# A change to a kernel

A Trainium2 kernel in raw Bass. Each change is traced through the code before it is run; then its result is given, and at the end why.

## The inputs

From the reference program:

~~~python
kernel_name = 'mk_early_fusion_d1_tok_img512_r4_22b54b'
~~~

The reference program's inputs, by name, type and shape:

~~~text
x: float32 [8, 3, 112, 112]
txt: float32 [8, 128, 128]
L0_tok_W_patch: float32 [768, 128]
L0_tok_b_patch: float32 [128]
L0_tok_pos_embed: float32 [1, 49, 128]
L0_tok_W_coord: float32 [128, 8]
L0_tok_b_coord: float32 [8]
L0_tok_W_spinor: float32 [128, 4]
L0_tok_b_spinor: float32 [4]
L0_tok_W_embed: float32 [8, 128]
L0_tok_b_embed: float32 [128]
L0_tok_ln_gamma: float32 [128]
L0_tok_ln_beta: float32 [128]
L0_tok_W_out: float32 [128, 128]
L0_tok_b_out: float32 [128]
L0_attn_W_qkv: float32 [128, 384]
L0_attn_b_qkv: float32 [384]
L0_attn_W_out: float32 [128, 128]
L0_attn_b_out: float32 [128]
L0_attn_decay_logits: float32 [8]
L0_attn_ln_g: float32 [128]
L0_attn_ln_b: float32 [128]
L0_ffn_attn_w: float32 [128, 1]
L0_ffn_attn_b: float32 [1]
L0_ffn_gate_w: float32 [128, 8]
L0_ffn_gate_b: float32 [8]
L0_ffn_w1: float32 [8, 128, 512]
L0_ffn_b1: float32 [8, 512]
L0_ffn_w2: float32 [8, 512, 128]
L0_ffn_b2: float32 [8, 128]
~~~

## The kernel

This version passes the check below. Parts that the changes do not touch are left out, as marked.

~~~python
from contextlib import ExitStack
import numpy as np
import concourse.bass as bass
from concourse import mybir
F32 = mybir.dt.float32
BF16 = mybir.dt.bfloat16
I32 = mybir.dt.int32
U32 = mybir.dt.uint32
ALU = mybir.AluOpType
ACT = mybir.ActivationFunctionType
AX_X = mybir.AxisListType.X
BATCH, CHANNELS, IMAGE, PATCH = 8, 3, 112, 16
GRID = IMAGE // PATCH
PATCHES = GRID * GRID
PATCH_DIM = CHANNELS * PATCH * PATCH
PATCH_CHUNKS = PATCH_DIM // 128
TEXT = 128
D = 128
COORDS, SPINOR = 8, 4
SPINOR_AT = 32
SEQ = PATCHES + TEXT
COLS = BATCH * SEQ
TOK_COLS = BATCH * PATCHES
TOK_HALF = TOK_COLS // 2
SPLIT = PATCH_CHUNKS // 2
HEADS = 8
HEAD = D // HEADS
EXPERTS, HIDDEN, TOP = 8, 512, 2
HID_CHUNKS = HIDDEN // 128
EPS = 1e-5
PER = 2
GROUPS = BATCH // PER
GC = PER * SEQ
BANK = 512
TILE = PER * PATCHES
TEXT_COLS = PER * TEXT
LO = 128
HI = SEQ - LO
PAIR_COLS = 2 * SEQ + 2 * HI
UNITS = BATCH * TOP
WARM_UPS = 8
LATE_GROUPS = (1, 2, 3)
MATS = [("center", D), ("coord_spinor", SPINOR_AT + SPINOR), ("embed", D), ("pos", PATCHES), ("head_mask", HEADS),
        ("tok_out", D), ("qkv", 3 * D), ("attn_out", D), ("gate", EXPERTS), ("bias_v", D), ("bias_gate", EXPERTS),
        ("block_ones", D), ("causal", LO), ("diag", BATCH * TOP), ("ones_mean", D), ("spinor_sum", D),
        ("causal_hi", HI), ("position", SEQ)]
VECS = ["b_patch", "b_coord_spinor", "b_embed", "tok_gamma", "tok_beta", "b_tok_out", "b_q", "b_k", "b_attn_out",
        "decay", "attn_gamma", "attn_beta", "pool_w", "pool_b"]
EARLY = 5
AT = {}
for _name, _n in MATS[:EARLY] + [(_v, 1) for _v in VECS] + MATS[EARLY:]:
    AT[_name] = (sum(n for _, n in AT.values()), _n)
PARAM_COLS = sum(n for _, n in AT.values())
EARLY_COLS = AT["tok_out"][0]
MID_COLS = AT["attn_out"][0]
LOADED_COLS = AT["ones_mean"][0]
CHAINS = ((0,), (1,), (2, 3))
CODES = SPINOR_AT + SPINOR
MS = D + SPINOR
W1_AT, W2_AT, B1_AT, B2_AT = 0, HIDDEN, 2 * HIDDEN, 2 * HIDDEN + HID_CHUNKS
EXPERT_COLS = B2_AT + 1
def build(nc, patches, text, w_patch, params, experts, out):
    ctx = ExitStack()
    with ctx:
        def sb(name, shape, dt=F32):
            return ctx.enter_context(nc.sbuf_tensor(name, shape, dt))
        def sem(name):
            return ctx.enter_context(nc.semaphore(name))
        prm = sb("prm", [128, LOADED_COLS])
        patch_in = sb("patch_in", [128, 2, PATCH_CHUNKS, TOK_HALF])
        patch_w = sb("patch_w", [128, PATCH_CHUNKS, D])
        expert_w = sb("expert_w", [128, EXPERTS, EXPERT_COLS])
        x_tok = sb("x_tok", [128, 2, TOK_HALF])
        ident = sb("ident", [128, 128])
        mean_tab = sb("mean_tab", [128, 128])
        code_rows = sb("code_rows", [CODES, 128])
        w_codes = sb("w_codes", [128, MS])
# ... lines 78 to 157 left out
        ps = ctx.enter_context(nc.psum_tensor("ps", [128, 8 * BANK], F32))
        def P(name):
            at, n = AT[name]
            return prm[:, at:at + n]
        def bank(k, n=GC, rows=slice(0, 128), at=0):
            return ps[rows, k * BANK + at:k * BANK + at + n]
        def gcols(t, g):
            return t[:, g * GC:(g + 1) * GC]
        def bcols(t, b):
            return t[:, b * SEQ:(b + 1) * SEQ]
        def rcols(t, b):
            return t[:, bass.ds(b * SEQ, SEQ)]
        VALUE, AV, POST_X, POST_Y = range(4, 8)
        ROW = 32
        PAIRS = HEADS // 2
        HIGH_AT = 2 * SEQ
        def row_group(j):
            return slice(ROW * j, ROW * j + ROW)
        def score_banks(n):
            two = ps[:, 2 * n * BANK:(2 * n + 2) * BANK].rearrange("p (k c) -> p k c", k=2)
            return two[:, :, 0:PAIR_COLS]
        HID_BANKS = ((0, 1), (2, 3), (AV, POST_X))
        OUT_BANKS = (VALUE, POST_Y)
        GATE_AT = PER * SEQ
        SPREAD_AT = GATE_AT + EXPERTS
        GATE_BANKS = (VALUE, 3, VALUE, VALUE)
        SPREAD_BANKS = (3, POST_Y, AV, AV)
        GATES_AT = (GATE_AT, GATE_AT, GATE_AT, SPREAD_AT)
        SPREADS_AT = (SPREAD_AT, SPREAD_AT, SPREAD_AT, SPREAD_AT + 2 * PER * TOP)
        def post_x(g):
            return (POST_X, POST_Y, POST_X, VALUE)[g]
        def out_var_bank(g):
            return 0 if g in (1, 2) else post_y(g)
        def post_y(g):
            return (POST_Y, POST_X, POST_Y, AV)[g]
        CHAIN_BANKS = ((0, 1), (2, 3), (VALUE, AV))
        SETUP_BANK = AV
        TEXT_BANKS = (POST_X, POST_Y, POST_X, POST_Y)
        QK_BANKS = ((0, 1), (POST_X, POST_Y), (POST_X, POST_Y), (POST_X, POST_Y))
        def by_batch(t, g):
            return t[:, g * GC:(g + 1) * GC].rearrange("p (b l) -> p b l", b=PER)
        def pairs_of_half(t, a):
            return t[:, a * BATCH // 2 * TEXT:(a + 1) * BATCH // 2 * TEXT].rearrange("p (b l) -> p b l", l=TEXT)
        def text_of(t, g):
            return by_batch(t, g)[:, :, PATCHES:SEQ]
        def dense(t, g):
            return t[:, g * TEXT_COLS:(g + 1) * TEXT_COLS]
        def pairs_of(flat):
            return flat.rearrange("p (b l) -> p b l", b=PER)
        def images_of(t, k):
            first, n = CHAINS[k][0], len(CHAINS[k]) * PER
            return t[:, :].rearrange("p (b l) -> p b l", b=BATCH)[:, PER * first:PER * first + n, 0:PATCHES]
        def tiles_of(t, k):
            return t[:, CHAINS[k][0]:CHAINS[k][-1] + 1, :]
        def tiles_before(k):
            return CHAINS[k][0]
        def tiles_through(k):
            return CHAINS[k][-1] + 1
        def chain_of(g):
            return g if g < 2 else 2
        def x_tile(t):
            return x_tok[:, t // 2, (t % 2) * TILE:(t % 2 + 1) * TILE]
        def rows_place(k, which, i, n=D, width=D, at=0):
            return bank(CHAIN_BANKS[k][which], n, slice(0, TILE), at=i * width + at)
        def cols_place(k, which, i):
            return bank(CHAIN_BANKS[k][which], TILE, at=i * TILE)
        def cols_of_chain(k, which):
            return bank(CHAIN_BANKS[k][which], len(CHAINS[k]) * TILE)
        def text_bank(g, at=0):
            return bank(TEXT_BANKS[g], TEXT_COLS, at=at)
        def group_decay(t):
            return t[:, :].unsqueeze(1).to_broadcast([128, PER, SEQ])
        def hid_set(u):
            return u if u < 2 else (u - 2) % 3
        def last_in_set(u):
            return u - 2 if u < 4 else u - 3
        def hid_place(u, c):
            return bank(HID_BANKS[hid_set(u)][c // 2], SEQ, at=(c % 2) * SEQ)
        def out_place(u):
            if u < 2:
                return bank(POST_Y, SEQ, at=u * SEQ)
            return bank(OUT_BANKS[u % 2], SEQ)
        patch_w_loaded = [sem(f"patch_w_loaded{n}") for n in range(2)]
# ... lines 241 to 276 left out
        tokens_turned = sem("tokens_turned")
        xn_image_ready = sem("xn_image_ready")
        image_beta_ready = sem("image_beta_ready")
        masks_ready = sem("masks_ready")
        pair_mask_ready = sem("pair_mask_ready")
# ... lines 282 to 302 left out
        text_rstd_ready = sem("text_rstd_ready")
        text_normed = sem("text_normed")
        q_done = [sem(f"q_done{n}") for n in range(4)]
        q_parts_ready = [sem(f"q_parts_ready{n}") for n in range(4)]
# ... lines 307 to 377 left out
        def _(pool):
# ... lines 379 to 395 left out
            def decay_keys(g):
                pool.wait_ge(decay_ready, 2)
                pool.wait_ge(k_elu_ready[g], 1)
                nc.gpsimd.tensor_tensor(by_batch(k_dec, g), by_batch(k_seq, g), group_decay(decay_k),
                                        ALU.mult).then_inc(k_dec_ready[g], 1)
            def multiply_sums(g):
                pool.wait_ge(q_elu_ready[g], 1)
                pool.wait_ge(k_sum_ready, PER * (g + 1))
                nc.gpsimd.tensor_tensor(gcols(qk_sum, g), gcols(q_seq, g), gcols(k_sum, g),
                                        ALU.mult).then_inc(qk_sum_ready, 1)
            def add_beta(g):
                pool.wait_ge(text_loaded[g // 2], 16)
                nc.gpsimd.tensor_scalar(text_of(h_beta, g), pairs_of(dense(h_text, g)), P("attn_beta"), None,
                                        ALU.add).then_inc(h_beta_ready, 1)
# ... lines 410 to 439 left out
            def late_exponent(g):
                pool.wait_ge(gates_shifted, g - LATE_GROUPS[0] + 1)
                nc.gpsimd.tensor_tensor(gl[:, g, 2, :], euler[:], gl[:, g, 4, :], ALU.pow).then_inc(gate_exp_ready, 1)
            def fetch(u):
                if u >= 8:
                    pool.wait_ge(eo_ready, u - 7)
                elif u >= 4:
                    pool.wait_ge(copy_scores_done, BATCH)
                e = pool.value_load(expert_of[0:1, u:u + 1], min_val=0, max_val=EXPERTS - 1)
                nc.gpsimd.tensor_copy(w_fix[u % 8], expert_w[:, bass.ds(e, 1), :].rearrange("p a n -> p (a n)"))\
                    .then_inc(w_fixed, 1)
# ... lines 451 to 466 left out
        def _(act):
# ... lines 468 to 486 left out
            def token_weights():
                act.wait_ge(tok_weights_done, 1)
                nc.scalar.activation(w_tokens[:], bank(SETUP_BANK, D), ACT.Identity).then_inc(tok_weights_ready, 1)
                nc.scalar.activation(b_tokens[:], bank(SETUP_BANK, D, slice(0, TILE), at=D), ACT.Identity)\
                    .then_inc(tok_weights_ready, 1)
            def square_text(g):
                act.wait_ge(text_centered, g + 1)
                nc.scalar.activation(dense(sq1, g), text_bank(g), ACT.Square).then_inc(text_squared, 1)
            def rstd_text(g):
                act.wait_ge(text_var_done, g + 1)
                nc.scalar.activation(dense(sq1, g), text_bank(g, TEXT_COLS), ACT.Ln, bias=eps_col[:, 0:1])\
                    .then_inc(text_log, 1)
                act.wait_ge(text_log, g + 1)
                nc.scalar.activation(dense(rstd1, g), dense(sq1, g), ACT.Exp, scale=-0.5)\
                    .then_inc(text_rstd_ready, 1)
            def spinor_square(k):
                act.wait_ge(codes_done, k + 1)
                for i, t in enumerate(CHAINS[k]):
                    nc.scalar.activation(spinor_sq[:, t, :], rows_place(k, 1, i, SPINOR, MS, at=D), ACT.Square,
                                         accum_out=k0[:, t:t + 1]).then_inc(k0_ready, 1)
            def keep_enh_cols(k):
                act.wait_ge(enh_turned, k + 1)
                nc.scalar.activation(tiles_of(enh_cols, k).rearrange("p n c -> p (n c)"), cols_of_chain(k, 0),
                                     ACT.Identity).then_inc(enh_cols_ready, 1)
            def enh_rstd(k):
                two = slice(tiles_before(k), tiles_through(k))
                act.wait_ge(enh_stats_ready, tiles_through(k))
                nc.scalar.activation(tok_rstd[:, 0, 0, two], tok_stats[:, 0, two, 1], ACT.Ln, bias=eps_col[0:TILE, 0:1])\
                    .then_inc(enh_log, 1)
                act.wait_ge(enh_log, k + 1)
                nc.scalar.activation(tok_rstd[:, 0, 1, two], tok_rstd[:, 0, 0, two], ACT.Exp, scale=-0.5)\
                    .then_inc(enh_rstd_ready, 1)
            def h_rstd(k):
                two = slice(tiles_before(k), tiles_through(k))
                act.wait_ge(h_stats_ready, tiles_through(k))
                nc.scalar.activation(tok_rstd[:, 1, 0, two], tok_stats[:, 1, two, 1], ACT.Ln, bias=eps_col[0:TILE, 0:1])\
                    .then_inc(h_log, 1)
                act.wait_ge(h_log, k + 1)
                nc.scalar.activation(tok_rstd[:, 1, 1, two], tok_rstd[:, 1, 0, two], ACT.Exp, scale=-0.5)\
                    .then_inc(h_rstd_ready, 1)
            def image_beta(k):
                act.wait_ge(h_turned, k + 1)
                nc.scalar.activation(images_of(h_beta, k), cols_of_chain(k, 1).rearrange("p (b l) -> p b l", l=PATCHES),
                                     ACT.Identity, bias=P("attn_beta")).then_inc(image_beta_ready, 1)
            def q_parts(g):
                act.wait_ge(q_done[g], 1)
                nc.scalar.activation(gcols(q_exp, g), bank(QK_BANKS[g][0]), ACT.Exp, bias=P("b_q"))\
                    .then_inc(q_parts_ready[g], 1)
                nc.scalar.activation(gcols(q_seq, g), bank(QK_BANKS[g][0]), ACT.Relu, bias=P("b_q"))\
                    .then_inc(q_parts_ready[g], 1)
            def k_parts(g):
                act.wait_ge(k_done[g], 1)
                nc.scalar.activation(gcols(k_exp, g), bank(QK_BANKS[g][1]), ACT.Exp, bias=P("b_k"))\
                    .then_inc(k_parts_ready[g], 1)
                nc.scalar.activation(gcols(k_seq, g), bank(QK_BANKS[g][1]), ACT.Relu, bias=P("b_k"))\
                    .then_inc(k_parts_ready[g], 1)
            decays()
            token_weights()
            square_text(0)
            spinor_square(0)
            spinor_square(1)
            square_text(1)
            keep_enh_cols(0)
            enh_rstd(0)
            keep_enh_cols(1)
            enh_rstd(1)
            rstd_text(0)
            h_rstd(0)
            h_rstd(1)
            rstd_text(1)
            image_beta(0)
            image_beta(1)
            q_parts(0)
            spinor_square(2)
            k_parts(0)
            keep_enh_cols(2)
            enh_rstd(2)
            q_parts(1)
            h_rstd(2)
            k_parts(1)
            def copy_late(b):
                act.wait_ge(copy_scores_done, b + 1)
                nc.scalar.activation(s_all[b % 2][:, 2:4, :], score_banks(1), ACT.Identity).then_inc(copied, 1)
            def den_reciprocal(g):
                act.wait_ge(den_done, g + 1)
                nc.scalar.activation(den_log[g % 2][:], bank(VALUE), ACT.Ln, bias=eps_col[:, 1:2],
                                     scale=float(HEAD) ** -0.5)\
                    .then_inc(den_log_ready, 1)
                act.wait_ge(den_log_ready, g + 1)
                nc.scalar.activation(gcols(rden, g), den_log[g % 2][:], ACT.Exp, scale=-1.0)\
                    .then_inc(rden_ready, 1)
            def square_out(g):
                act.wait_ge(out_done, g + 1)
                nc.scalar.activation(sq2[:, g % 2, :], bank(post_x(g)), ACT.Square, bias=out_stat[:, 3:4])\
                    .then_inc(out_squared, 1)
            def rstd_out(g):
                act.wait_ge(out_var_done, g + 1)
                nc.scalar.activation(sq2[:, g % 2, :], bank(out_var_bank(g)), ACT.Ln, bias=eps_col[:, 0:1])\
                    .then_inc(out_log, 1)
                act.wait_ge(out_log, g + 1)
                nc.scalar.activation(rstd2[:, g % 2, :], sq2[:, g % 2, :], ACT.Exp, scale=-0.5)\
                    .then_inc(out_rstd_ready, 1)
            def square_h1(g):
                act.wait_ge(h1_centered, g + 1)
                nc.scalar.activation(sq2[:, g % 2, :], bank(post_y(g)), ACT.Square).then_inc(h1_squared, 1)
            def rstd_h1(g):
                act.wait_ge(h1_var_done, g + 1)
                nc.scalar.activation(sq2[:, g % 2, :], bank(post_x(g)), ACT.Ln, bias=eps_col[:, 0:1])\
                    .then_inc(h1_log, 1)
                act.wait_ge(h1_log, g + 1)
                nc.scalar.activation(rstd2[:, g % 2, :], sq2[:, g % 2, :], ACT.Exp, scale=-0.5)\
                    .then_inc(h1_rstd_ready, 1)
            def exp_pool(g):
                act.wait_ge(score_bias_ready, g + 1)
                for b in (PER * g, PER * g + 1):
                    nc.scalar.activation(bcols(pool_exp, b), bank(post_x(g), SEQ, at=(b % PER) * SEQ), ACT.Exp,
                                         bias=score_bias[:, b:b + 1], accum_out=exp_sum[:, b:b + 1])\
                        .then_inc(pool_exp_ready, 1)
            def gelu_hidden(u):
                if u >= 3:
                    act.wait_ge(down_done, u - 2)
                for c in range(HID_CHUNKS):
                    if c % 2 == 0:
                        act.wait_ge(up_done, u * 2 + (c // 2 + 1))
                    nc.scalar.activation(hid[u % 3][:, c, :], hid_place(u, c), ACT.Gelu,
                                         bias=w_fix[u % 8][:, B1_AT + c:B1_AT + c + 1]).then_inc(hid_ready, 1)
            def exp_gate(g):
                act.wait_ge(gate_shift_ready, g + 1)
                nc.scalar.activation(gl[:, g, 2, :], gl[:, g, 0, :], ACT.Exp, bias=gl[:, g, 1, 0:1],
                                     accum_out=gl[:, g, 1, 1:2]).then_inc(gate_exp_ready, 1)
            image_beta(2)
            copy_late(0)
            square_text(2)
            square_text(3)
            rstd_text(2)
            copy_late(1)
            rstd_text(3)
            den_reciprocal(0)
            q_parts(2)
            k_parts(2)
            copy_late(2)
            den_reciprocal(1)
            q_parts(3)
            k_parts(3)
            copy_late(3)
            square_out(0)
            rstd_out(0)
            copy_late(4)
            den_reciprocal(2)
            square_h1(0)
            rstd_h1(0)
# ... lines 638 to 664 left out
            def gelu_out(u):
                act.wait_ge(down_done, max(u + 1, 2))
                if u >= 2:
                    act.wait_ge(acc_ready, u - 1)
                nc.scalar.activation(eo[u % 2], out_place(u), ACT.Gelu,
                                     bias=w_fix[u % 8][:, B2_AT:B2_AT + 1]).then_inc(eo_ready, 1)
# ... lines 671 to 676 left out
        def _(dve):
# ... lines 678 to 697 left out
            def code_weights():
                dve.wait_ge(code_rows_done, 1)
                dve.tensor_copy(code_rows[:], bank(SETUP_BANK, 128, slice(0, CODES))).then_inc(code_rows_ready, 1)
                dve.tensor_tensor(manifold_col[:], P("b_embed"), bank(SETUP_BANK, 1, at=D), ALU.add)\
                    .then_inc(code_rows_ready, 1)
                dve.wait_ge(code_rows_ready, 2)
                dve.tensor_scalar(manifold_bias[:], ones[:, 0:TILE], manifold_col[:], None, ALU.mult)\
                    .then_inc(manifold_bias_ready, 1)
            def keep_code_weights():
                dve.wait_ge(w_codes_done, 1)
                dve.tensor_copy(w_codes[:, 0:D], bank(SETUP_BANK, D)).then_inc(w_codes_ready, 1)
            def token_gamma():
                dve.wait_ge(mid_params_loaded, 16)
                dve.tensor_scalar(w_gamma[:], P("tok_out"), P("tok_gamma"), None, ALU.mult).then_inc(w_gamma_ready, 1)
            def projection_weights():
                dve.wait_ge(params_loaded, 16)
                dve.reduce_sum(out_stat[:, 0:1], P("attn_out"), axis=AX_X).then_inc(w_out_step, 1)
                dve.tensor_scalar(pool_w128[:], ones[:, 0:128], P("pool_w"), None, ALU.mult).then_inc(w_out_step, 1)
                dve.wait_ge(w_out_step, 2)
                dve.tensor_scalar(out_stat[:, 1:2], out_stat[:, 0:1], 1.0 / D, None, ALU.mult)\
                    .then_inc(w_out_step, 1)
                dve.wait_ge(w_out_step, 3)
                dve.tensor_scalar(w_out_c[:], P("attn_out"), out_stat[:, 1:2], None, ALU.subtract)\
                    .then_inc(w_out_step, 1)
            def decay_tables():
                dve.wait_ge(decay_ready, 2)
                dve.wait_ge(pair_mask_ready, 1)
                for r in range(2):
                    dve.tensor_scalar(decay_pair[:, r, :], decay_q[:], pair_mask[:, r:r + 1], float(HEAD) ** -0.5,
                                      ALU.mult, ALU.mult).then_inc(pair_decay_ready, 1)
            def projection_bias():
                dve.wait_ge(v_done, 1)
                dve.tensor_tensor(out_stat[:, 3:4], P("b_attn_out"), bank(VALUE, 1, at=2 * D), ALU.subtract)\
                    .then_inc(w_out_step, 1)
            def add_positions(t):
                a, i = t // 2, t % 2
                dve.wait_ge(embed_done, a + 1)
                dve.scalar_tensor_tensor(out=pairs_of(x_tile(t)), in0=pairs_of(bank(VALUE, TILE, at=i * TILE)),
                                         scalar=P("b_patch"),
                                         in1=P("pos").unsqueeze(1).to_broadcast([128, PER, PATCHES]),
                                         op0=ALU.add, op1=ALU.add).then_inc(x_ready, 1)
            def keep_x_rows(k):
                n = len(CHAINS[k])
                dve.wait_ge(x_split, k + 1)
                dve.tensor_copy(tiles_of(x_rows, k).rearrange("p n c -> p (n c)"),
                                bank(CHAIN_BANKS[k][0], n * D, slice(0, TILE))).then_inc(x_kept, 1)
            def enhance(k):
                dve.wait_ge(x_kept, k + 1)
                for i, t in enumerate(CHAINS[k]):
                    dve.wait_ge(k0_ready, tiles_through(k))
                    dve.scalar_tensor_tensor(out=enh_rows[:, t, :], in0=rows_place(k, 1, i, D, MS), scalar=k0[:, t:t + 1],
                                             in1=x_rows[:, t, :], op0=ALU.mult, op1=ALU.add).then_inc(enh_ready, 1)
            def enh_stats(k):
                for t in CHAINS[k]:
                    dve.wait_ge(enh_ready, t + 1)
                    dve.bn_stats(tok_sums[:, 0, t, :], enh_rows[:, t, :]).then_inc(enh_summed, 1)
                for t in CHAINS[k]:
                    dve.wait_ge(enh_summed, t + 1)
                    dve.bn_aggr(tok_stats[:, 0, t, :], tok_sums[:, 0, t, :]).then_inc(enh_stats_ready, 1)
            def tokens(k):
                if k == 0:
                    dve.wait_ge(tok_weights_ready, 2)
                dve.wait_ge(enh_rstd_ready, k + 1)
                dve.wait_ge(tokens_done, k + 1)
                for i, t in enumerate(CHAINS[k]):
                    dve.scalar_tensor_tensor(out=h_rows[:, t, :], in0=rows_place(k, 1, i), scalar=tok_rstd[:, 0, 1, t:t + 1],
                                             in1=b_tokens[:], op0=ALU.mult, op1=ALU.add).then_inc(h_rows_ready, 1)
            def h_stats(k):
                for t in CHAINS[k]:
                    dve.wait_ge(h_rows_ready, t + 1)
                    dve.bn_stats(tok_sums[:, 1, t, :], h_rows[:, t, :]).then_inc(h_summed, 1)
                for t in CHAINS[k]:
                    dve.wait_ge(h_summed, t + 1)
                    dve.bn_aggr(tok_stats[:, 1, t, :], tok_sums[:, 1, t, :]).then_inc(h_stats_ready, 1)
            def normalize_tokens(k):
                dve.wait_ge(h_rstd_ready, k + 1)
                for t in CHAINS[k]:
                    dve.tensor_scalar(x_rows[:, t, :], h_rows[:, t, :], tok_stats[:, 1, t, 0:1], tok_rstd[:, 1, 1, t:t + 1],
                                      ALU.subtract, ALU.mult).then_inc(tokens_normed, 1)
            def keep_image(k):
                dve.wait_ge(tokens_turned, k + 1)
                dve.tensor_copy(images_of(xn, k), cols_of_chain(k, 0).rearrange("p (b l) -> p b l", l=PATCHES))\
                    .then_inc(xn_image_ready, 1)
            def normalize_text(g):
                dve.wait_ge(text_rstd_ready, g + 1)
                dve.tensor_tensor(text_of(xn, g), pairs_of(text_bank(g)), pairs_of(dense(rstd1, g)),
                                  ALU.mult).then_inc(text_normed, 1)
            def elu_q(g):
                dve.wait_ge(q_parts_ready[g], 2)
                dve.scalar_tensor_tensor(out=gcols(q_seq, g), in0=gcols(q_exp, g), scalar=1.0, in1=gcols(q_seq, g),
                                         op0=ALU.min, op1=ALU.add).then_inc(q_elu_ready[g], 1)
            def pair_queries(g):
                shape = [128, 2, PER, SEQ]
                dve.wait_ge(pair_decay_ready, 2)
                dve.wait_ge(q_elu_ready[g], 1)
                dve.tensor_tensor(q_pair[:, :, g * GC:(g + 1) * GC].rearrange("p r (b l) -> p r b l", b=PER),
                                  by_batch(q_seq, g).unsqueeze(1).to_broadcast(shape),
                                  decay_pair[:].unsqueeze(2).to_broadcast(shape), ALU.mult).then_inc(q_pair_ready[g], 1)
            def elu_k(g):
                dve.wait_ge(k_parts_ready[g], 2)
                dve.scalar_tensor_tensor(out=gcols(k_seq, g), in0=gcols(k_exp, g), scalar=1.0, in1=gcols(k_seq, g),
                                         op0=ALU.min, op1=ALU.add).then_inc(k_elu_ready[g], 1)
            def decay_keys(g):
                dve.wait_ge(k_elu_ready[g], 1)
                dve.tensor_tensor(by_batch(k_dec, g), by_batch(k_seq, g), group_decay(decay_k),
                                  ALU.mult).then_inc(k_dec_ready[g], 1)
            def running_sums(b):
                dve.wait_ge(k_elu_ready[b // PER], 1)
                dve.tensor_tensor_scan(bcols(k_sum, b), lam[:, 3:4].to_broadcast([128, SEQ]), bcols(k_seq, b), 0.0,
                                       ALU.mult, ALU.add).then_inc(k_sum_ready, 1)
            code_weights()
            token_gamma()
            keep_code_weights()
            decay_tables()
            add_positions(0)
            add_positions(1)
            keep_x_rows(0)
            enhance(0)
            keep_x_rows(1)
            enhance(1)
            enh_stats(0)
            enh_stats(1)
            tokens(0)
            h_stats(0)
            tokens(1)
            h_stats(1)
            normalize_text(0)
            normalize_tokens(0)
            keep_image(0)
            normalize_tokens(1)
            keep_image(1)
            add_positions(2)
            add_positions(3)
            normalize_text(1)
            keep_x_rows(2)
            enhance(2)
            enh_stats(2)
            elu_q(0)
            pair_queries(0)
            elu_k(0)
            decay_keys(0)
            tokens(2)
            h_stats(2)
            elu_q(1)
            normalize_tokens(2)
            keep_image(2)
            elu_k(1)
            pair_queries(1)
            projection_weights()
            def add_value_bias(b):
                dve.wait_ge(v_done, b + 1)
                if b >= 2:
                    dve.wait_ge(av_done, b - 1)
                if b == 0:
                    dve.wait_ge(bias_v_ready, 1)
                halves = v_all[b % 2][:].rearrange("p (j r) (a c) -> p j (r a) c", r=2, a=2)[:, :, 0:4:3, :]
                dve.tensor_tensor(halves, bank(VALUE, 2 * D).rearrange("p (j r c) -> p j r c", r=2, c=HEAD),
                                  bias_v2[:].rearrange("p (j r c) -> p j r c", r=2, c=HEAD),
                                  ALU.add).then_inc(v_ready, 1)
            def mask(b):
                dve.wait_ge(mask_scores_done, b + 1)
                if b == 0:
                    dve.wait_ge(masks_ready, 3)
                dve.tensor_tensor(s_all[b % 2][:, 0:2, :], score_banks(0),
                                  mask_all[:].unsqueeze(1).to_broadcast([128, 2, PAIR_COLS]),
                                  ALU.mult).then_inc(masked, 1)
            def divide(b):
                dve.wait_ge(rden_ready, b // PER + 1)
                dve.wait_ge(av_done, b + 1)
                dve.tensor_tensor(bcols(att, b), bank(AV, SEQ), bcols(rden, b), ALU.mult).then_inc(att_ready, 1)
            def residual(g):
                dve.wait_ge(out_rstd_ready, g + 1)
# ... lines 870 to 873 left out
                dve.wait_ge(h_beta_ready, g + 1)
                dve.wait_ge(image_beta_ready, chain_of(g) + 1)
                dve.wait_ge(out_mul, g + 1)
                dve.scalar_tensor_tensor(out=gcols(h1, g), in0=attn_x[:, g % 2, :], scalar=P("attn_gamma"),
                                         in1=gcols(h_beta, g), op0=ALU.mult, op1=ALU.add).then_inc(h1_ready, 1)
            def normalize_h1(g):
                dve.wait_ge(h1_rstd_ready, g + 1)
                dve.tensor_tensor(gcols(xn3, g), bank(post_y(g)), rstd2[:, g % 2, :], ALU.mult).then_inc(h1_normed, 1)
# ... lines 882 to 900 left out
            def gate_logits(g):
                dve.wait_ge(gate_done, g + 1 if g < 2 else GROUPS)
                dve.tensor_tensor(gl[:, g, 0, :], bank(GATE_BANKS[g], EXPERTS, slice(0, PER), at=GATES_AT[g]),
                                  P("bias_gate")[0:PER, :], ALU.add).then_inc(gate_logits_ready, 1)
                dve.wait_ge(gate_logits_ready, g + 1)
                dve.tensor_reduce(gl[:, g, 1, 0:1], gl[:, g, 0, :], axis=AX_X, op=ALU.max, negate=True)\
                    .then_inc(gate_shift_ready, 1)
# ... lines 908 to 941 left out
            def shift_gates(g):
                dve.wait_ge(gate_shift_ready, g + 1)
                dve.tensor_scalar(gl[:, g, 4, :], gl[:, g, 0, :], gl[:, g, 1, 0:1], None, ALU.add)\
                    .then_inc(gates_shifted, 1)
            def sum_gates(g):
                dve.wait_ge(gate_exp_ready, g + 1)
                dve.reduce_sum(gl[:, g, 1, 1:2], gl[:, g, 2, :], axis=AX_X).then_inc(gates_summed, 1)
            def keep_gates(g):
                n = PER * TOP
                dve.wait_ge(gate_bcast_done, g + 1 if g < 2 else GROUPS)
                src, at = SPREAD_BANKS[g], SPREADS_AT[g]
                dve.tensor_copy(gate_all[:, g * n:(g + 1) * n], bank(src, n, at=at)).then_inc(gates_ready, 1)
                dve.tensor_copy(expert_of[:, g * n:(g + 1) * n], bank(src, n, slice(0, 1), at=at + n))\
                    .then_inc(gates_ready, 1)
# ... lines 956 to 1010 left out
            def combine(b):
                u = 2 * b
                dve.wait_ge(eo_ready, u + 1)
                dve.scalar_tensor_tensor(out=acc, in0=eo[0], scalar=gate_all[:, u:u + 1], in1=bcols(h1, b),
                                         op0=ALU.mult, op1=ALU.add).then_inc(acc_ready, 1)
            def combine_last(b):
                u = 2 * b + 1
                dve.wait_ge(acc_ready, u)
                dve.wait_ge(eo_ready, u + 1)
                dve.scalar_tensor_tensor(out=bcols(out_sb, b), in0=eo[1], scalar=gate_all[:, u:u + 1], in1=acc,
                                         op0=ALU.mult, op1=ALU.add).then_inc(acc_ready, 1)
                dve.wait_ge(acc_ready, u + 1)
# ... lines 1023 to 1051 left out
        def _(pe):
            def mm(*args, **kw):
                return nc.tensor.matmul(*args, **kw)
# ... lines 1055 to 1057 left out
            def keep_warm(products, at):
                for _ in range(products):
                    mm(bank(at, SEQ), ones[:, 0:128], ones[:], start=True, stop=True)
            def embed(a, first, end):
                if a == 1 and first == 0:
                    pe.wait_ge(x_ready, 2)
                for c in range(first, end):
                    if c % SPLIT == 0:
                        pe.wait_ge(patches_loaded[a][c // SPLIT], 16)
                        pe.wait_ge(patch_w_loaded[c // SPLIT], 16)
                    last = mm(bank(VALUE, TOK_HALF), patch_w[:, c, :], patch_in[:, a, c, :], start=(c == 0),
                              stop=(c == PATCH_CHUNKS - 1))
                if end == PATCH_CHUNKS:
                    last.then_inc(embed_done, 1)
            def turn_codes():
                pe.wait_ge(ident_ready, 2)
                mm(bank(SETUP_BANK, 128, slice(0, CODES)), P("coord_spinor"), ident[:], start=True, stop=True)
                mm(bank(SETUP_BANK, 1, at=D), P("embed")[0:CODES, :], P("b_coord_spinor")[0:CODES, :], start=True,
                   stop=True).then_inc(code_rows_done, 1)
            def fuse_codes():
                pe.wait_ge(code_rows_ready, 2)
                mm(bank(SETUP_BANK, D), code_rows[:], P("embed")[0:CODES, :], start=True, stop=True)\
                    .then_inc(w_codes_done, 1)
            def fuse_tokens():
                pe.wait_ge(w_gamma_ready, 1)
                pe.wait_ge(bias_rows_ready, 2)
                pe.wait_ge(w_codes_ready, 1)
                mm(bank(SETUP_BANK, D), center, w_gamma[:], start=True, stop=True)
                mm(bank(SETUP_BANK, D, slice(0, TILE), at=D), beta_rows[:], P("tok_out"), start=True, stop=False)
                mm(bank(SETUP_BANK, D, slice(0, TILE), at=D), out_bias_rows[:], ident[:], start=False, stop=True)\
                    .then_inc(tok_weights_done, 1)
            def code_biases(k):
                if k == 0:
                    pe.wait_ge(manifold_bias_ready, 1)
                    pe.wait_ge(code_bias_ready, 1)
                elif k == 2:
                    pe.wait_ge(tok_weights_ready, 2)
                for i in range(len(CHAINS[k])):
                    mm(rows_place(k, 1, i, D, MS), manifold_bias[:], ident[:], start=(i == 0), stop=False)
                    mm(rows_place(k, 1, i, SPINOR, MS, at=D), code_bias[:], ident[0:CODES, SPINOR_AT:CODES], start=False,
                       stop=False)
            def split_tokens(k):
                pe.wait_ge(x_ready, tiles_through(k))
                for i, t in enumerate(CHAINS[k]):
                    rows = mm(rows_place(k, 0, i), x_tile(t), ident[:], start=True, stop=True)
                rows.then_inc(x_split, 1)
                if k == 0:
                    pe.wait_ge(w_codes_ready, 1)
                    pe.wait_ge(spinor_w_ready, 1)
                for i, t in enumerate(CHAINS[k]):
                    codes = mm(rows_place(k, 1, i, MS, MS), x_tile(t), w_codes[:], start=False,
                               stop=(i == len(CHAINS[k]) - 1))
                codes.then_inc(codes_done, 1)
            def turn_enhanced(k):
                pe.wait_ge(x_kept, k + 1)
                for i, t in enumerate(CHAINS[k]):
                    pe.wait_ge(enh_ready, t + 1)
                    turned = mm(cols_place(k, 0, i), enh_rows[:, t, :], ident[0:TILE, 0:TILE], start=True, stop=True)
                turned.then_inc(enh_turned, 1)
            def project_tokens(k):
                pe.wait_ge(enh_cols_ready, k + 1)
                if k == 0:
                    pe.wait_ge(tok_weights_ready, 2)
                for i, t in enumerate(CHAINS[k]):
                    rows = mm(rows_place(k, 1, i), enh_cols[:, t, :], w_tokens[:], start=True, stop=True)
                rows.then_inc(tokens_done, 1)
            def turn_h(k):
                for i, t in enumerate(CHAINS[k]):
                    pe.wait_ge(h_rows_ready, tiles_through(k))
                    turned = mm(cols_place(k, 1, i), h_rows[:, t, :], ident[0:TILE, 0:TILE], start=True, stop=True)
                turned.then_inc(h_turned, 1)
            def turn_tokens(k):
                for i, t in enumerate(CHAINS[k]):
                    pe.wait_ge(tokens_normed, t + 1)
                    turned = mm(cols_place(k, 0, i), x_rows[:, t, :], ident[0:TILE, 0:TILE], start=True, stop=True)
                turned.then_inc(tokens_turned, 1)
            def center_text(g):
                pe.wait_ge(text_loaded[g // 2], 16)
                if g == 2:
                    pe.wait_ge(q_parts_ready[1], 2)
                elif g == 3:
                    pe.wait_ge(k_parts_ready[1], 2)
                mm(text_bank(g), center, dense(h_text, g), start=True, stop=True).then_inc(text_centered, 1)
            def variance_text(g):
                pe.wait_ge(text_squared, g + 1)
                mm(text_bank(g, TEXT_COLS), mean, dense(sq1, g), start=True, stop=True).then_inc(text_var_done, 1)
            def project_qk(g):
                pe.wait_ge(xn_image_ready, chain_of(g) + 1)
                pe.wait_ge(text_normed, g + 1)
                if g == 0:
                    pe.wait_ge(image_beta_ready, 1)
                elif g == 1:
                    pe.wait_ge(text_normed, 2)
                elif g == 2:
                    pe.wait_ge(text_normed, 4)
                else:
                    pe.wait_ge(q_parts_ready[2], 2)
                mm(bank(QK_BANKS[g][0]), qkv[:, 0:D], gcols(xn, g), start=True, stop=True).then_inc(q_done[g], 1)
                if g == 3:
                    pe.wait_ge(k_parts_ready[2], 2)
                mm(bank(QK_BANKS[g][1]), qkv[:, D:2 * D], gcols(xn, g), start=True, stop=True).then_inc(k_done[g], 1)
            pe.wait_ge(setup_vec, 3)
            keep_warm(WARM_UPS, POST_Y)
            embed(0, 0, SPLIT)
            pe.wait_ge(early_params_loaded, 16)
            turn_codes()
            embed(0, SPLIT, PATCH_CHUNKS)
            fuse_codes()
            center_text(0)
            pe.wait_ge(mid_params_loaded, 16)
            fuse_tokens()
            code_biases(0)
            split_tokens(0)
            code_biases(1)
            split_tokens(1)
            center_text(1)
            variance_text(0)
            turn_enhanced(0)
            turn_enhanced(1)
            embed(1, 0, 2)
            project_tokens(0)
            project_tokens(1)
            variance_text(1)
            embed(1, 2, 4)
            turn_h(0)
            embed(1, 4, PATCH_CHUNKS)
            turn_h(1)
            turn_tokens(0)
            turn_tokens(1)
            project_qk(0)
            code_biases(2)
            split_tokens(2)
            project_qk(1)
            turn_enhanced(2)
            project_tokens(2)
            pe.wait_ge(params_loaded, 16)
            def denominators(g):
                pe.wait_ge(qk_sum_ready, g + 1)
                pe.wait_ge(v_ready, (2, 3, 5, 7)[g])
                mm(bank(VALUE), P("block_ones"), gcols(qk_sum, g), start=True, stop=True).then_inc(den_done, 1)
            def values(b):
                if b == 0:
                    pe.wait_ge(xn_image_ready, 3)
                else:
                    pe.wait_ge(v_ready, b)
                if b == 1:
                    pe.wait_ge(w_out_step, 5)
                if b in (2, 3, 5, 7):
                    pe.wait_ge(den_log_ready, (2, 3, 5, 7).index(b) + 1)
                at = b * SEQ
                mm(bank(VALUE, D), xn[:, at:at + LO], qkv[:, 2 * D:3 * D], start=True, stop=True)
                if b == 0:
                    mm(bank(VALUE, 1, at=2 * D), mean, P("b_attn_out"), start=True, stop=True)
                mm(bank(VALUE, D, at=D), xn[:, at + HI:at + SEQ], qkv[:, 2 * D:3 * D], start=True, stop=True)\
                    .then_inc(v_done, 1)
            def scores(b):
                at = b * SEQ
                if b % PER == 0:
                    pe.wait_ge(q_pair_ready[b // PER], 1)
                    pe.wait_ge(k_dec_ready[b // PER], 1)
                if b == 0:
                    pe.wait_ge(image_beta_ready, 2)
                    pe.wait_ge(xn_image_ready, 2)
                else:
                    pe.wait_ge(masked, b)
                    pe.wait_ge(copied, b)
                if b == 6:
                    pe.wait_ge(out_log, 2)
                for j in range(PAIRS):
                    mm(bank(j, 2 * SEQ), k_dec[row_group(j), at:at + LO], q_pair[row_group(j), :, at:at + SEQ],
                       start=True, stop=True)
                for j in range(PAIRS):
                    high = mm(bank(j, 2 * HI, at=HIGH_AT), k_dec[row_group(j), at + HI:at + SEQ],
                              q_pair[row_group(j), :, at + LO:at + SEQ], start=True, stop=True)
                    if j == 1:
                        high.then_inc(mask_scores_done, 1)
                high.then_inc(copy_scores_done, 1)
            def attend(b):
                pe.wait_ge(v_ready, b + 1)
                pe.wait_ge(masked, b + 1)
                pe.wait_ge(late_masked, 3 * b + 3)
                if b == 0:
                    pe.wait_ge(image_beta_ready, 3)
                else:
                    pe.wait_ge(att_ready, b)
                p = b % 2
                for r in range(2):
                    for j in range(PAIRS):
                        mm(bank(AV, SEQ, row_group(j)), v_all[p][:, 2 * j + r, :],
                           s_all[p][:, j, r * SEQ:(r + 1) * SEQ], start=(r == 0), stop=False)
                    for j in range(PAIRS):
                        last = mm(bank(AV, HI, row_group(j), at=LO), v_all[p][:, HEADS + 2 * j + r, :],
                                  s_all[p][:, j, HIGH_AT + r * HI:HIGH_AT + (r + 1) * HI], start=False, stop=(r == 1))
                last.then_inc(av_done, 1)
            def project_out(g):
                pe.wait_ge(att_ready, PER * (g + 1))
                if g == 0:
                    pe.wait_ge(q_parts_ready[3], 2)
                elif g < GROUPS - 1:
                    pe.wait_ge(h1_normed, g)
                mm(bank(post_x(g)), w_out_c[:], gcols(att, g), start=True, stop=True).then_inc(out_done, 1)
            def variance_out(g):
                pe.wait_ge(out_squared, g + 1)
                if g == 0:
                    pe.wait_ge(k_parts_ready[3], 2)
                elif g < GROUPS - 1:
                    pe.wait_ge(masked, (6, BATCH)[g - 1])
                mm(bank(out_var_bank(g)), mean, sq2[:, g % 2, :], start=True, stop=True).then_inc(out_var_done, 1)
            def center_h1(g):
                pe.wait_ge(h1_ready, g + 1)
                if g in (1, 2):
                    pe.wait_ge(pool_exp_ready, PER * g)
                mm(bank(post_y(g)), center, gcols(h1, g), start=True, stop=True).then_inc(h1_centered, 1)
            def variance_h1(g):
                pe.wait_ge(h1_squared, g + 1)
                mm(bank(post_x(g)), mean, sq2[:, g % 2, :], start=True, stop=True).then_inc(h1_var_done, 1)
            def pool_scores(g):
                pe.wait_ge(h1_normed, g + 1)
                mm(bank(post_x(g)), pool_w128[:], gcols(xn3, g), start=True, stop=True).then_inc(score_done, 1)
            def gates(g):
                pe.wait_ge(pooled_ready, g + 1)
                if g == 0:
                    pe.wait_ge(v_ready, BATCH)
                elif g == 1:
                    pe.wait_ge(gates_ready, 2)
                elif g == GROUPS - 2:
                    pe.wait_ge(pool_exp_ready, BATCH)
                mm(bank(GATE_BANKS[g], EXPERTS, slice(0, PER), at=GATES_AT[g]), pooled[:, PER * g:PER * g + PER], P("gate"),
                   start=True, stop=True).then_inc(gate_done, 1)
            def spread_gates(g):
                pe.wait_ge(gate_rows_ready, 2 * (g + 1))
                if g == 0:
                    pe.wait_ge(copied, BATCH)
                elif g == 1:
                    pe.wait_ge(h1_normed, GROUPS - 1)
                elif g == GROUPS - 2:
                    pe.wait_ge(hid_ready, 5 * HID_CHUNKS)
                mm(bank(SPREAD_BANKS[g], 2 * PER * TOP, at=SPREADS_AT[g]), ones[0:PER, 0:128],
                   gate_rows[:, g, :, :].rearrange("p k n -> p (k n)"), start=True, stop=True)\
                    .then_inc(gate_bcast_done, 1)
            scores(0)
            turn_h(2)
            turn_tokens(2)
            center_text(2)
            center_text(3)
            values(0)
            variance_text(2)
            values(1)
            variance_text(3)
            scores(1)
            denominators(0)
            attend(0)
            project_qk(2)
            values(2)
            scores(2)
            denominators(1)
            attend(1)
            project_qk(3)
            values(3)
            scores(3)
            attend(2)
            project_out(0)
            values(4)
# ... lines 1321 to 1347 left out
            def up(u):
                pe.wait_ge(w_fixed, u + 1)
                if u == 4:
                    pe.wait_ge(h1_normed, GROUPS)
                    pe.wait_ge(pool_exp_ready, PER * (last))
                elif u >= 2:
                    pe.wait_ge(hid_ready, HID_CHUNKS * (last_in_set(u) + 1))
                if u == 7:
# ... lines 1356 to 1361 left out
            def down(u):
                pe.wait_ge(hid_ready, u * HID_CHUNKS + HID_CHUNKS)
                if u == 1:
                    pe.wait_ge(gates_ready, 4)
                elif u == 2:
                    pe.wait_ge(gate_logits_ready, GROUPS)
                elif u >= 3:
                    pe.wait_ge(eo_ready, u - 1)
                for c in range(HID_CHUNKS):
# ... lines 1371 to 1408 left out
def _param_array(t):
    prm = np.zeros((128, PARAM_COLS), np.float32)
    def put(name, a, row=0):
        at, n = AT[name]
        a = np.asarray(a, np.float32)
        a = a[:, None] if a.ndim == 1 else a
        prm[row:row + a.shape[0], at:at + a.shape[1]] = a
    at, _ = AT["coord_spinor"]
# ... lines 1417 to 1453 left out
def kernel(**inputs):
# ... lines 1455 to 1471 left out
    args = [nc.dram_tensor(k, a.shape, mybir.dt.from_np(a.dtype), kind="ExternalInput").ap()
            for k, a in arrays.items()]
    out = nc.dram_tensor("out", (D, COLS), F32, kind="ExternalOutput").ap()
# ... lines 1475 to 1478 left out
~~~

## The check

Each version is built for the chip and then run in the instruction-level simulator with its race detector on. The run must end, and the outputs must be finite and agree with the reference within bounds. A version can fail by a data race, a semaphore race, a deadlock, NaN or inf, wrong values, a read of memory that it has not written, or a refusal by the build. The simulator fills memory that was never written with NaN and refuses most reads of bytes that still belong to an earlier tile.

## Change 1, to the kernel above

~~~diff
--- before.py
+++ after.py
@@ -54,7 +54,7 @@
 EARLY_COLS = AT["tok_out"][0]
 MID_COLS = AT["attn_out"][0]
 LOADED_COLS = AT["ones_mean"][0]
-CHAINS = ((0,), (1,), (2, 3))
+CHAINS = ((0, 1), (2, 3))
 CODES = SPINOR_AT + SPINOR
 MS = D + SPINOR
 W1_AT, W2_AT, B1_AT, B2_AT = 0, HIDDEN, 2 * HIDDEN, 2 * HIDDEN + HID_CHUNKS
@@ -190,9 +190,9 @@
             return 0 if g in (1, 2) else post_y(g)
         def post_y(g):
             return (POST_Y, POST_X, POST_Y, AV)[g]
-        CHAIN_BANKS = ((0, 1), (2, 3), (VALUE, AV))
+        CHAIN_BANKS = ((0, 1), (VALUE, AV))
         SETUP_BANK = AV
-        TEXT_BANKS = (POST_X, POST_Y, POST_X, POST_Y)
+        TEXT_BANKS = (2, 3, POST_X, POST_Y)
         QK_BANKS = ((0, 1), (POST_X, POST_Y), (POST_X, POST_Y), (POST_X, POST_Y))
         def by_batch(t, g):
             return t[:, g * GC:(g + 1) * GC].rearrange("p (b l) -> p b l", b=PER)
@@ -214,7 +214,7 @@
         def tiles_through(k):
             return CHAINS[k][-1] + 1
         def chain_of(g):
-            return g if g < 2 else 2
+            return g // 2
         def x_tile(t):
             return x_tok[:, t // 2, (t % 2) * TILE:(t % 2 + 1) * TILE]
         def rows_place(k, which, i, n=D, width=D, at=0):
@@ -544,25 +544,20 @@
             token_weights()
             square_text(0)
             spinor_square(0)
-            spinor_square(1)
             square_text(1)
             keep_enh_cols(0)
             enh_rstd(0)
+            rstd_text(0)
+            h_rstd(0)
+            rstd_text(1)
+            image_beta(0)
+            q_parts(0)
+            spinor_square(1)
+            k_parts(0)
             keep_enh_cols(1)
             enh_rstd(1)
-            rstd_text(0)
-            h_rstd(0)
+            q_parts(1)
             h_rstd(1)
-            rstd_text(1)
-            image_beta(0)
-            image_beta(1)
-            q_parts(0)
-            spinor_square(2)
-            k_parts(0)
-            keep_enh_cols(2)
-            enh_rstd(2)
-            q_parts(1)
-            h_rstd(2)
             k_parts(1)
             def copy_late(b):
                 act.wait_ge(copy_scores_done, b + 1)
@@ -614,7 +609,7 @@
                 act.wait_ge(gate_shift_ready, g + 1)
                 nc.scalar.activation(gl[:, g, 2, :], gl[:, g, 0, :], ACT.Exp, bias=gl[:, g, 1, 0:1],
                                      accum_out=gl[:, g, 1, 1:2]).then_inc(gate_exp_ready, 1)
-            image_beta(2)
+            image_beta(1)
             copy_late(0)
             square_text(2)
             square_text(3)
@@ -813,34 +808,27 @@
             add_positions(1)
             keep_x_rows(0)
             enhance(0)
-            keep_x_rows(1)
-            enhance(1)
             enh_stats(0)
-            enh_stats(1)
             tokens(0)
             h_stats(0)
-            tokens(1)
-            h_stats(1)
             normalize_text(0)
             normalize_tokens(0)
             keep_image(0)
-            normalize_tokens(1)
-            keep_image(1)
             add_positions(2)
             add_positions(3)
             normalize_text(1)
-            keep_x_rows(2)
-            enhance(2)
-            enh_stats(2)
+            keep_x_rows(1)
+            enhance(1)
+            enh_stats(1)
             elu_q(0)
             pair_queries(0)
             elu_k(0)
             decay_keys(0)
-            tokens(2)
-            h_stats(2)
+            tokens(1)
+            h_stats(1)
             elu_q(1)
-            normalize_tokens(2)
-            keep_image(2)
+            normalize_tokens(1)
+            keep_image(1)
             elu_k(1)
             pair_queries(1)
             projection_weights()
@@ -1090,7 +1078,7 @@
                 if k == 0:
                     pe.wait_ge(manifold_bias_ready, 1)
                     pe.wait_ge(code_bias_ready, 1)
-                elif k == 2:
+                else:
                     pe.wait_ge(tok_weights_ready, 2)
                 for i in range(len(CHAINS[k])):
                     mm(rows_place(k, 1, i, D, MS), manifold_bias[:], ident[:], start=(i == 0), stop=False)
@@ -1146,8 +1134,6 @@
                 pe.wait_ge(text_normed, g + 1)
                 if g == 0:
                     pe.wait_ge(image_beta_ready, 1)
-                elif g == 1:
-                    pe.wait_ge(text_normed, 2)
                 elif g == 2:
                     pe.wait_ge(text_normed, 4)
                 else:
@@ -1168,28 +1154,22 @@
             fuse_tokens()
             code_biases(0)
             split_tokens(0)
-            code_biases(1)
-            split_tokens(1)
             center_text(1)
             variance_text(0)
             turn_enhanced(0)
-            turn_enhanced(1)
             embed(1, 0, 2)
             project_tokens(0)
-            project_tokens(1)
             variance_text(1)
             embed(1, 2, 4)
             turn_h(0)
             embed(1, 4, PATCH_CHUNKS)
-            turn_h(1)
             turn_tokens(0)
-            turn_tokens(1)
             project_qk(0)
-            code_biases(2)
-            split_tokens(2)
+            code_biases(1)
+            split_tokens(1)
             project_qk(1)
-            turn_enhanced(2)
-            project_tokens(2)
+            turn_enhanced(1)
+            project_tokens(1)
             pe.wait_ge(params_loaded, 16)
             def denominators(g):
                 pe.wait_ge(qk_sum_ready, g + 1)
@@ -1197,7 +1177,7 @@
                 mm(bank(VALUE), P("block_ones"), gcols(qk_sum, g), start=True, stop=True).then_inc(den_done, 1)
             def values(b):
                 if b == 0:
-                    pe.wait_ge(xn_image_ready, 3)
+                    pe.wait_ge(xn_image_ready, 2)
                 else:
                     pe.wait_ge(v_ready, b)
                 if b == 1:
@@ -1216,8 +1196,7 @@
                     pe.wait_ge(q_pair_ready[b // PER], 1)
                     pe.wait_ge(k_dec_ready[b // PER], 1)
                 if b == 0:
-                    pe.wait_ge(image_beta_ready, 2)
-                    pe.wait_ge(xn_image_ready, 2)
+                    pe.wait_ge(text_normed, 2)
                 else:
                     pe.wait_ge(masked, b)
                     pe.wait_ge(copied, b)
@@ -1237,7 +1216,7 @@
                 pe.wait_ge(masked, b + 1)
                 pe.wait_ge(late_masked, 3 * b + 3)
                 if b == 0:
-                    pe.wait_ge(image_beta_ready, 3)
+                    pe.wait_ge(image_beta_ready, 2)
                 else:
                     pe.wait_ge(att_ready, b)
                 p = b % 2
@@ -1296,8 +1275,8 @@
                    gate_rows[:, g, :, :].rearrange("p k n -> p (k n)"), start=True, stop=True)\
                     .then_inc(gate_bcast_done, 1)
             scores(0)
-            turn_h(2)
-            turn_tokens(2)
+            turn_h(1)
+            turn_tokens(1)
             center_text(2)
             center_text(3)
             values(0)
~~~

### Trace

1. The diff, in order.
- `CHAINS` becomes `((0, 1), (2, 3))`: two chains of two tiles, k = 0, 1.
- `CHAIN_BANKS` becomes `((0, 1), (VALUE, AV))`; banks 2 and 3 leave the chains. `TEXT_BANKS` becomes `(2, 3, POST_X, POST_Y)`.
- `chain_of(g)` becomes `g // 2`: 0, 0, 1, 1.
- ACT: chain calls are renumbered and regrouped; `image_beta(2)` becomes `image_beta(1)`.
- DVE: the third chain's calls are folded into k = 1.
- PE `code_biases`: the `tok_weights_ready` wait moves from k == 2 to `else`.
- PE `project_qk`: the branch `elif g == 1: pe.wait_ge(text_normed, 2)` is removed.
- PE order: chain calls are renumbered.
- `values(0)`: `xn_image_ready` 3 becomes 2. `scores(0)`: two waits become `text_normed` 2. `attend(0)`: `image_beta_ready` 3 becomes 2. `turn_h(2)`/`turn_tokens(2)` become k = 1.

2. Sizes in the chain banks. MS = 128 + 4 = 132, so two code tiles take 264 columns of bank 1. Two row tiles take 256, and two column tiles take 2·98 = 196. Each is below 512.

3. Does a second tile in bank 1 lose its bias? `code_biases(0)` gives `start=(i == 0)` only on the first matmul; the rest, and `split_tokens`, use `start=False`. The first matmul clears the written bits of the whole bank over the written quadrants, as the Trainium skill's PSUM page states. Tile 1's bias at column 132 therefore overwrites, and the later product adds. Columns are disjoint between tiles, and the spinor columns at 128 to 131 are separate too. This holds.

4. Do ACT and DVE meet in bank 1? `spinor_square(0)` reads it twice, each read raising `k0_ready`. `enhance(0)` waits `k0_ready >= tiles_through(0)` = 2, so both ACT reads have ended. `project_tokens(0)` then overwrites bank 1 after `enh_cols_ready >= 1`. That increment follows `enh_turned`, which follows `enh_ready >= 2`. The order is closed.

5. Bank 0 of chain 0. `turn_enhanced(0)` waits `x_kept >= 1`, after DVE's read of the rows. `turn_tokens(0)` waits `tokens_normed`, which comes long after `enh_cols_ready`. `keep_image(0)` waits `tokens_turned >= 1`, raised by the last of the two transposes. Bank 1's `turn_h(0)` waits `h_rows_ready >= 2`, so both DVE reads of the projected tokens are done.

6. Text banks 2 and 3. `center_text(0)` writes columns 0 to 255 of bank 2; `variance_text(0)` writes 256 to 511 after `text_squared >= 1`. ACT's `rstd_text(0)` reads after `text_var_done >= 1`, and DVE's `normalize_text(0)` after `text_rstd_ready >= 1`. Bank 3 is handled the same way with count 2. No chain now uses these banks; the next printed writer is `scores(0)`, which waits `text_normed >= 2`.

7. Chain 1's entry. `code_biases(1)` writes AV after `tok_weights_ready >= 2`, both ACT reads of `SETUP_BANK`. `split_tokens(1)` waits `x_ready >= tiles_through(1)` = 4, after all DVE reads of VALUE by `add_positions`. The increments come from `add_positions(2)` and `(3)`, which wait `embed_done >= 2`; PE issues that embed earlier. No cycle arises here.

8. `project_qk(0)`. It waits `xn_image_ready >= 1`, `text_normed >= 1` and `image_beta_ready >= 1`. DVE reaches `normalize_text(0)`, `normalize_tokens(0)`, `keep_image(0)`; ACT reaches `image_beta(0)` after `rstd_text(1)`. PE issued `variance_text(1)` and `turn_h(0)` before. All three are met, and banks 0 and 1 have been read out.

9. `project_qk(1)`. The first waits are `xn_image_ready >= chain_of(1) + 1` = 1 and `text_normed >= 2`; both can be met, so the deleted `text_normed` 2 was redundant. Which branch does g = 1 now take? The ladder reads `if g == 0`, `elif g == 2`, `else: pe.wait_ge(q_parts_ready[2], 2)`. With the g == 1 arm gone, g = 1 falls into the `else`, formerly reached by g = 3 alone. PE thus waits for `q_parts_ready[2]` to reach 2.

10. Who raises `q_parts_ready[2]`? The printed increments are `.then_inc(q_parts_ready[g], 1)` twice in `q_parts(g)`, so only `q_parts(2)` on ACT supplies index 2. It starts with `act.wait_ge(q_done[2], 1)`. `q_done[2]` comes from `project_qk(2)` on PE, called after `attend(0)`, well after `project_qk(1)` in the same PE stream. PE therefore waits on an event that its own later instruction must cause.

11. Can ACT move past? In its stream `q_parts(2)` stands after `q_parts(1)`, which waits `q_done[1]`, and that is raised by the blocked matmul itself. Before that, `keep_enh_cols(1)` waits `enh_turned >= 2`, from `turn_enhanced(1)`, also behind the blocked PE. DVE stops in `tokens(1)` at `enh_rstd_ready >= 2`. The semaphores are one per g, so no other increment stands in. The cycle is complete on every schedule.

12. Remaining places. `values(0)` at 2, `attend(0)` at 2 and `scores(0)` at `text_normed` 2 match two chains: `xn_image_ready` and `image_beta_ready` each end at 2. For `scores(0)` the removed waits concerned banks 0 to 3. Banks 0 and 1 are covered by `q_pair_ready[0]` and `k_dec_ready[0]`, which follow ACT's reads in `q_parts(0)` and `k_parts(0)`; banks 2 and 3 are covered by DVE's text reads. These lines lie after the block and are never reached.

13. Weighing. Steps 3 to 8 show no race or bad value before `project_qk(1)`. There the fall-through to `q_parts_ready[2]` stops PE for ever. Forecast: the version should hang with PE, ACT and DVE waiting on each other, and so fail by deadlock.

Verdict before the run: it deadlocks (chance of passing: 2 in 100).

### Result

The version deadlocked.

~~~text
DeadlockException: Deadlock detected!
simulate(): machine quiescent with 29 timeline(s) still parked — deadlock:
  core 0 I-104: parked on SemWait { wait: SyncWait { sync_type: semaphore, id: 161, ant_name: Some("k_elu_ready1"), wait_mode: sem_ge_imm, wait_value: Some(1), wait_reg: None }, receive_overhead_ns: 35 }
  core 0 I-1357: parked on SemWait { wait: SyncWait { sync_type: semaphore, id: 188, ant_name: Some("q_parts_ready2"), wait_mode: sem_ge_imm, wait_value: Some(2), wait_reg: None }, receive_overhead_ns: 29 }
  core 0 I-1969: parked on SemWait { wait: SyncWait { sync_type: semaphore, id: 154, ant_name: Some("acc_ready"), wait_mode: sem_ge_reg, wait_value: None, wait_reg: Some("SP_tmp_67") }, receive_overhead_ns: 0 }
  core 0 I-491: parked on SemWait { wait: SyncWait { sync_type: semaphore, id: 127, ant_name: Some("enh_turned"), wait_mode: sem_ge_imm, wait_value: Some(2), wait_reg: None }, receive_overhead_ns: 8 }
[cut]
~~~

## Trying a fix

Steps 9 to 11 found this: I-1357, parked on `q_parts_ready2` for 2, is `project_qk(1)` in the `else`; I-491, on `enh_turned` for 2, is ACT's `keep_enh_cols(1)` behind it. The message is cut. The last arm must serve g = 3 alone.

~~~diff
--- before.py
+++ after.py
@@ -1137,5 +1137,5 @@
                 elif g == 2:
                     pe.wait_ge(text_normed, 4)
-                else:
+                elif g == 3:
                     pe.wait_ge(q_parts_ready[2], 2)
                 mm(bank(QK_BANKS[g][0]), qkv[:, 0:D], gcols(xn, g), start=True, stop=True).then_inc(q_done[g], 1)
~~~

With g = 1 in no arm, `project_qk(1)` needs only `xn_image_ready` 1 and `text_normed` 2, which DVE supplies without it. Its banks POST_X and POST_Y no longer hold text 0 or 1, and only PE's warm-up products wrote there before. `turn_enhanced(1)` then frees ACT, and the later counts of 2 fit two chains. The risk left is a stale chain count in a left-out line; it seems small. Chance of passing: 88 in 100.

The patched version passed the check.

The run confirms that sending g = 1 into no arm ends the cycle, and that the rest of change 1, the reduced counts included, passes in the simulator. The patched version was not run on a chip. The patch cures the fault: `project_qk(1)` keeps `text_normed` at 2 through the line for g + 1, and g = 3 keeps its wait. Nothing of the change is given up, and the printed code shows no other place to mend.

## Why change 1 failed

The deciding rule is from the code: an engine's stream cannot wait on an event that its own later instruction must cause. In the kernel before the change, the `elif g == 1` arm kept g = 1 out of the `else`.

A chip would hang too: the wait cannot be met, and the Trainium skill's page on debugging hangs names an unsatisfiable set of semaphore waits as a usual cause. Not run on hardware.

The trace in hindsight. The forecast of a deadlock was right. Step 9 decided it, by running the ladder for g = 1 and finding the `else`; steps 10 and 11 closed the cycle. These three steps hold and rest on printed lines. Step 12's checks of the reduced counts lay behind the block; the patched version changes only the `else` to `elif g == 3:`, so its pass supports them in the simulator.

To carry over. When a branch is deleted from an if/elif/else that picks waits by index, even one whose own wait is redundant, run the ladder for the deleted index and check whether the `else` it now enters waits on an increment that, directly or through another engine, can come only after something its own engine issues later.
